# A change to a kernel

A Trainium2 kernel in raw Bass. Each change is traced through the code before it is run; then its result is given, and at the end why.

## The inputs

From the reference program:

~~~python
kernel_name = 'mk_xattn_ffn_d4_seqx_r8_4d8c52'
~~~

The reference program's inputs, by name, type and shape:

~~~text
x: float32 [2, 256, 128]
ctx_1024: float32 [2, 512, 128]
fside_BxS2_0: float32 [2, 512]
L0_xattn_w_out: float32 [128, 128]
L0_xattn_b_out: float32 [128]
L0_ffn_Wg: float32 [128, 8]
L0_ffn_alpha: float32 [8]
L0_ffn_ln_w: float32 [8, 128]
L0_ffn_ln_b: float32 [8, 128]
L0_ffn_fc1_w: float32 [8, 128, 512]
L0_ffn_fc1_b: float32 [8, 512]
L0_ffn_fc2_w: float32 [8, 512, 128]
L0_ffn_fc2_b: float32 [8, 128]
L1_xattn_Wq: float32 [128, 128]
L1_xattn_bq: float32 [128]
L1_xattn_Wk: float32 [128, 128]
L1_xattn_bk: float32 [128]
L1_xattn_Wv: float32 [128, 128]
L1_xattn_bv: float32 [128]
L1_xattn_Wo: float32 [128, 128]
L1_xattn_bo: float32 [128]
L1_ffn_index_b: int32 [256]
L1_ffn_index_t: int32 [256]
L1_ffn_sw1: float32 [64, 128]
L1_ffn_sb1: float32 [64]
L1_ffn_sw2: float32 [64, 128]
L1_ffn_sb2: float32 [64]
L1_ffn_sw3: float32 [128, 64]
L1_ffn_sb3: float32 [128]
L1_ffn_s_ln_g: float32 [64]
L1_ffn_s_ln_b: float32 [64]
L1_ffn_sg_w: float32 [1, 128]
L1_ffn_sg_b: float32 [1]
L1_ffn_eg_w: float32 [8, 128]
L1_ffn_eg_b: float32 [8]
L1_ffn_exp_bias: float32 [8]
L1_ffn_ew1: float32 [8, 64, 128]
L1_ffn_eb1: float32 [8, 64]
L1_ffn_ew2: float32 [8, 64, 128]
L1_ffn_eb2: float32 [8, 64]
L1_ffn_ew3: float32 [8, 128, 64]
L1_ffn_eb3: float32 [8, 128]
L1_ffn_sel_ln_g: float32 [64]
L1_ffn_sel_ln_b: float32 [64]
L2_xattn_Wq: float32 [128, 128]
L2_xattn_Wk: float32 [128, 128]
L2_xattn_Wv: float32 [128, 128]
L2_ffn_clip_x: float32 [1]
L2_ffn_clip_down: float32 [1]
L2_ffn_w_gate: float32 [352, 128]
L2_ffn_w_up: float32 [352, 128]
L2_ffn_w_down: float32 [128, 352]
L3_xattn_Wq: float32 [128, 16, 64]
L3_xattn_bq: float32 [16, 64]
L3_xattn_Wk: float32 [128, 16, 64]
L3_xattn_bk: float32 [16, 64]
L3_xattn_Wv: float32 [128, 16, 64]
L3_xattn_bv: float32 [16, 64]
L3_xattn_Wo: float32 [16, 64, 128]
L3_xattn_bo: float32 [128]
L3_ffn_ln1_w: float32 [128]
L3_ffn_ln2_w: float32 [128]
L3_ffn_wqkv: float32 [192, 128]
L3_ffn_wo: float32 [128, 128]
L3_ffn_gate_w: float32 [8, 128]
L3_ffn_w13: float32 [8, 512, 128]
L3_ffn_w2: float32 [8, 128, 256]
~~~

## The kernel

This version passes the check below. Parts that the changes do not touch are left out, as marked.

~~~python
from contextlib import ExitStack
import numpy as np
import concourse.bass as bass
from concourse import mybir
F32 = mybir.dt.float32
BF16 = mybir.dt.bfloat16
I32 = mybir.dt.int32
U32 = mybir.dt.uint32
ALU = mybir.AluOpType
ACT = mybir.ActivationFunctionType
AX_X = mybir.AxisListType.X
ABSMAX = bass.bass_isa.ReduceOp.absmax
P = 128
NT = 4
T = NT * P
B = 2
SQ = T // B
SK = 512
NK = B * SK
KT = NK // P
H = 16
HD = 8
# ... lines 23 to 28 stand in the diff
F0 = 512
H1 = 64
NU = E + 1
# ... lines 32 to 36 left out
EPS = 1e-5
ROUND = 1.5 * 2.0 ** 23
# ... lines 39 to 47 stand in the diff
W_C = dict(w12=NU * P, w3=5 * P)
W_D = dict(wg1=NU, wq2=P, wk2=P, wv2=P, wqkv=192, wo3f=P,
           gate3=E, wo3=8 * P)
def columns(widths):
    at, out = 0, {}
# ... lines 53 to 56 left out
def mega_kernel(nc, d, out_dram):
    ctx = ExitStack()
    with ctx:
        def sb(name, shape, dt=F32):
            return ctx.enter_context(nc.sbuf_tensor(name, shape, dt))
# ... lines 62 to 67 left out
        const_t, C = pack("const_t", CONST)
        cols_t, CB = pack("cols_t", COLS)
        rows_t, RB = pack("rows_t", ROWS)
        wa_t, WA = pack("wa_t", W_A)
        wb_t, WB = pack("wb_t", W_B)
        wd_t, WD = pack("wd_t", W_D)
        Kst = sb("Kst", [P, H, NK], BF16)
        Qst = sb("Qst", [P, H, T], BF16)
        REP = sb("REP", [P, 4 * H * PAD], BF16)
        REPv = REP[:, :].rearrange("p (t h r) -> p t h r", t=4, h=H)
        VX = sb("VX", [P, 8192])
        Vaug = VX[:, 0:4096].rearrange("p (k h w) -> p k h w", k=KT, h=H)
        w12 = VX[:, 4096:4096 + NU * P]
# ... lines 81 to 86 stand in the diff
        fc2 = FC[:, 4096:8192].rearrange("p (e c n) -> p e c n", e=E, c=4)
        Q3 = FC[:, 0:4096].rearrange("p (r t) -> p r t", r=8)
# ... lines 89 to 114 left out
        K4 = FC[:, 6144:7168].bitcast(BF16).rearrange("p (h t) -> p h t", h=KV3)
# ... lines 116 to 124 left out
        xn = sb("xn", [P, NT, P])
        scr = sb("scr", [P, 4 * T])
        lnT = scr[:, 0:T]
        zT = scr[:, T:2 * T]
        Onat = scr[:, 2 * T:3 * T].rearrange("p (t n) -> p t n", t=NT)
# ... lines 130 to 136 stand in the diff
        identb = sb("identb", [P, P], BF16)
        maskb = sb("maskb", [P, 2, P], BF16)
        onesel = sb("onesel", [P, 4, P], BF16)
# ... lines 140 to 148 left out
        warmth = sb("warmth", [P, 2])
# ... lines 150 to 164 left out
        ps = ctx.enter_context(nc.psum_tensor("ps", [P, 8, 512], F32))
        def bank(b, n=1):
            return ps[:, b:b + n, :].rearrange("p b n -> p (b n)")
        def bankb(b):
            return ps[:, b, :].bitcast(BF16)
# ... lines 170 to 180 stand in the diff
            kv2_ready kv2_read q2_ready q2_read s2_ready nm2_ready p2_ready p2_turned pt2_ready
# ... lines 182 to 186 left out
            stored""".split()
        S = {n: sem(n) for n in names}
# ... lines 189 to 197 stand in the diff
        lots_till = []
        for n, (_, _, heads) in enumerate(tiles):
# ... lines 200 to 237 stand in the diff
            i.then_inc(done, 1)
        def spread_and_stack(eng, to_spread, to_stack):
            odd, done = (1, s.stack_act) if eng is nc.scalar else (0, s.stack_dve)
            def stack_lots(tile):
                for n, (tl, h0, nh) in enumerate(lots):
                    if tl == tile and n % 2 == odd:
                        eng.wait_ge(s.rep_turned, n + 1)
                        stack_copy(eng, n, tl, h0, nh).then_inc(done, 1)
            behind = list(to_stack)
            for n in to_spread:
                spread(eng, n)
                while behind and behind[0] <= n - 2:
# ... lines 250 to 255 stand in the diff
        LAG = 2
# ... lines 257 to 261 left out
        def pair3(n):
            g, c, qt = n // 4, n // 2 % 2, n % 2
            b, h0 = group_heads(2, g)
# ... lines 265 to 267 left out
        def add_expert(dve, e, count, b0, y_base=0):
# ... lines 269 to 272 left out
            for t in range(NT):
                i = dve.scalar_tensor_tensor(out=x[:, t, :], in0=y[:, t, :], scalar=comb[:, t, e:e + 1],
                                             in1=x[:, t, :], op0=ALU.mult, op1=ALU.add)
# ... lines 276 to 290 stand in the diff
            sp.dma_start(w12, d["w12"]).then_inc(s.ld_w12, 16)
            sp.dma_start(w3s, d["w3s"]).then_inc(s.ld_w3s, 16)
            sp.dma_start(b12, d["b12"]).then_inc(s.ld_b12, 16)
# ... lines 294 to 302 stand in the diff
            sp.dma_start(w2e, d["w2e"]).then_inc(s.ld_w2e, 16)
            sp.wait_ge(s.y_added, 2 * E)
            sp.dma_start(out_dram, x[:, :, :]).then_inc(s.stored, 16)
            sp.wait_ge(s.stored, 16)
        @block.gpsimd
        def _(pool):
            chain = [0]
            def link(ins):
# ... lines 311 to 341 stand in the diff
                link(pool.tensor_tensor(V3[:, k, :], V3[:, k, :], RB["bv3"], ALU.add))
                pool.tensor_scalar(V3[:, k, :], V3[:, k, :], CB["maskk"][:, k:k + 1], None, ALU.mult)\
# ... lines 344 to 368 left out
            rstd_of(9)
# ... lines 370 to 376 stand in the diff
        def _(act):
            def ln_out(k):
                act.wait_ge(s.xn_turned, TURNS.index(k) + 1)
                dst = zT if k == 2 else lnT
                if k in (9, 10):
                    w = CB["rms1"] if k == 9 else CB["rms2"]
                    act.activation(dst[:, :], bank(0), ACT.Copy, scale=w).then_inc(s.lnT_ready, 1)
                else:
                    act.copy(dst[:, :], bank(0)).then_inc(s.lnT_ready, 1)
            def attention(a):
                scale = SCALES[a]
                for step in range(G + 5):
                    g = step - 2
                    n_units = (UNIT[a + 1] - UNIT[a]) // G
                    for part in range(2):
                        if 0 <= g < G:
                            for u in range(part * n_units // 2, (part + 1) * n_units // 2):
                                n = UNIT[a] + g * n_units + u
                                act.wait_ge(s.st_ready, n + 1)
# ... lines 396 to 401 left out
                        if part == 0 and 0 <= step - 1 < G:
                            m = groups(a, step - 1)
# ... lines 404 to 411 stand in the diff
                        act.wait_ge(s.pv_ready, m + 1)
# ... lines 413 to 418 left out
            def queries3(r):
                act.wait_ge(s.q3_ready, r + 1)
                act.activation(Q3[:, r, :], bank(O_BANKS[r % 2]), ACT.Identity,
                               bias=bq3s[:, r:r + 1], scale=float(DH3) ** -0.5).then_inc(s.q3_out, 1)
            def attention3():
                for n in range(PAIRS3 + LAG):
                    m = n - LAG
                    for half in range(2):
# ... lines 427 to 436 left out
                        if n < PAIRS3:
# ... lines 438 to 441 left out
                            act.activation(P3[:, i % 8, :], bank(S_BANKS[n % 2][half]), ACT.Exp,
                                           bias=nm3[:, i % 8:i % 8 + 1],
# ... lines 444 to 446 left out
            def onat_out(n):
# ... lines 448 to 455 stand in the diff
            onat_out(0)
            act.wait_ge(s.ld_cols, 16)
# ... lines 458 to 461 left out
            for e in range(E):
                for c in range(4):
                    n = 4 * e + c
                    act.wait_ge(s.h_ready, n + 1)
                    if e >= 2:
# ... lines 467 to 479 stand in the diff
            ln_out(4)
            act.wait_ge(s.logit_ready, 2)
# ... lines 482 to 488 left out
            def values3(n0, n1):
                for n in range(n0, n1):
                    k, half = n // 2, n % 2
                    act.wait_ge(s.v3_ready, n + 1)
                    act.copy(V3[:, k, half * 512:(half + 1) * 512], bank(v3_bank(n))).then_inc(s.v3_act, 1)
# ... lines 494 to 501 left out
            act.activation(rstd[:, 0:NT * NU], ve[:, 0:NT * NU], ACT.Sqrt).then_inc(s.std1_ready, 1)
            values3(9, 12)
            for n in range(4):
# ... lines 505 to 507 left out
                act.copy(to, bank(6 + n % 2)).then_inc(s.kv2_read, 1)
# ... lines 509 to 541 left out
            act.copy(xqT[:, :], bankb(0)[:, 0:T]).then_inc(s.xqT_ready, 1)
# ... lines 543 to 554 left out
            queries3(1)
# ... lines 556 to 562 stand in the diff
            for e in range(E):
                for c in range(2):
                    act.wait_ge(s.h_ready, 4 * E + 4 * e + c + 1)
                    if 2 * e + c >= 2:
                        act.wait_ge(s.hd_ready, E + 2 * e + c - 1)
# ... lines 568 to 572 left out
        def _(dve):
            chain = [0]
            def link(ins):
                chain[0] += 1
                ins.then_inc(s.dve_done, 1)
                dve.wait_ge(s.dve_done, chain[0])
            told = {}
            def signal(ins, name):
                told[name] = told.get(name, 0) + 1
# ... lines 582 to 587 stand in the diff
                link(i)
                for t in range(NT):
                    i = dve.bn_aggr(mv[:, t, :], st6[:, t, :])
# ... lines 591 to 599 stand in the diff
                i.then_inc(s.xn_ready, 1)
            def rms_normalise(k):
                for t in range(NT):
                    i = dve.tensor_tensor_reduce(out=rest[:, t * P:(t + 1) * P], in0=x[:, t, :],
                                                 in1=x[:, t, :], scale=1.0 / P, scalar=0.0, op0=ALU.mult,
                                                 op1=ALU.add, accum_out=mv[:, t, 1:2])
                i.then_inc(s.var_ready, 1)
                dve.wait_ge(s.rstd_ready, k + 1)
# ... lines 608 to 619 stand in the diff
                signal(dve.tensor_copy(parts[:, 1, at:at + n], r), 'parts_ready')
                link(dve.tensor_tensor(r, r, parts[:, 1, at:at + n], ALU.subtract))
                signal(dve.tensor_copy(parts[:, 2, at:at + n], r), 'parts_ready')
# ... lines 623 to 723 left out
            def mix(j0, j1):
                for j, w in ((0, j0), (1, j1)):
                    i = dve.tensor_tensor(oh[:, j, :, :], oh[:, j, :, :],
# ... lines 727 to 751 stand in the diff
            project(0)
            normalise(1)
            dve.wait_ge(s.xn_ready, 2)
            normalise(2)
            dve.wait_ge(s.ld_cols, 16)
            dve.wait_ge(s.logit_ready, 1)
# ... lines 758 to 785 left out
            def hidden_input(e):
                if e >= 2:
# ... lines 788 to 830 stand in the diff
                i = dve.tensor_reduce(qs[:, 32 + 3 * m:35 + 3 * m],
# ... lines 832 to 840 left out
            dve.wait_ge(s.logit_ready, 2)
# ... lines 842 to 910 left out
                dve.tensor_scalar(ZT[:, r, :], bank(r), CB["gcol"][:, r:r + 1], None, ALU.mult)\
# ... lines 912 to 975 left out
            signal(dve.tensor_scalar(bq3s[:, :], CB["bq3"], float(DH3) ** -0.5, None, ALU.mult), 'bq3_ready')
# ... lines 977 to 985 left out
            dve.wait_ge(s.xn_ready, 9)
# ... lines 987 to 991 left out
            for pair in range(2):
# ... lines 993 to 1008 left out
                link(dve.tensor_tensor(q2, q2, qrot[:, 2 * pair:2 * pair + 2, :], ALU.add))
# ... lines 1010 to 1017 stand in the diff
            dve.wait_ge(s.xn_ready, 11)
            link(dve.tensor_tensor(x_f, x_f, zT, ALU.add))
            def route():
                dve.wait_ge(s.logit_ready, 3)
# ... lines 1022 to 1037 left out
            for e in range(E):
                for c in range(2):
# ... lines 1040 to 1043 left out
                    dve.tensor_tensor(actT[:, e % 2, c, :], SG[:, c, :], bank(2 + c), ALU.mult)\
                        .then_inc(s.hd_ready, 1)
# ... lines 1046 to 1051 left out
        def _(pe):
            ident = C["ident"]
            def turn_xn(k):
                pe.wait_ge(s.xn_ready, k + 1)
                for t in range(NT):
                    i = pe.transpose(bank(0)[:, t * P:(t + 1) * P], xn[:, t, :], ident)
                i.then_inc(s.xn_turned, 1)
            def stack(tile_range):
                for n, (tl, h0, nh) in enumerate(lots):
                    if tl not in tile_range:
                        continue
# ... lines 1063 to 1076 stand in the diff
                    if n >= 2:
# ... lines 1078 to 1084 stand in the diff
                            o = bank(n % 2)[:, c * P:(c + 1) * P]
                            pe.matmul(o, Qst[0:PAD, h0 + c, b * SQ:b * SQ + P], K4[0:PAD, h0 // 4, b * SQ:b * SQ + P],
# ... lines 1087 to 1096 left out
            def scores_exp(a, g, part):
                b, h0 = group_heads(a, g)
                n_units = (UNIT[a + 1] - UNIT[a]) // G
                pe.wait_ge(s.mrow_ready, groups(a, g) + 1)
                for u in range(part * n_units // 4, (part + 1) * n_units // 4):
# ... lines 1102 to 1105 left out
                    if a < 2:
                        h = h0 + u
# ... lines 1108 to 1114 stand in the diff
                            ok = o[:, c * SQ:(c + 2) * SQ].rearrange("p (c q) -> p c q", c=2)
                            pe.matmul(ok, K4[0:PAD, h0 // 4, b * SQ:b * SQ + P],
                                      Qst[0:PAD, h0 + c:h0 + c + 2, b * SQ:(b + 1) * SQ], start=True, stop=False)
# ... lines 1118 to 1123 left out
                    else:
                        ok = o[:, 0:512].rearrange("p (c q) -> p c q", c=4)
# ... lines 1126 to 1132 left out
                    i.then_inc(s.st_ready, 1)
            def turn_max(a, g):
# ... lines 1135 to 1139 left out
                if n and (back >= 0 or g == 0):
                    pe.wait_ge(s.o_ready, a * G + back + 1 if g else a * G)
# ... lines 1142 to 1249 left out
            def project(n, a, w):
                pe.wait_ge(s.o_ready, (a + 1) * G)
# ... lines 1252 to 1258 left out
            def project3():
                for t in range(NT):
                    pe.wait_ge(s.o3_ready, G // 2 if t < 2 else G)
# ... lines 1262 to 1266 left out
            def values3(n0, n1):
                for n in range(n0, n1):
                    if n >= 3:
                        pe.wait_ge(s.v3_act, n - 2 if n < 14 else n - 1)
# ... lines 1271 to 1280 stand in the diff
            turn_xn(1)
# ... lines 1282 to 1285 left out
            i.then_inc(s.logit_ready, 1)
            turn_xn(2)
            pe.wait_ge(s.ld_cols, 16)
            pe.wait_ge(s.ld_fc1, 16)
            pe.wait_ge(s.ld_fc2, 16)
            pe.wait_ge(s.lnT_ready, 2)
            def expert_up(e):
                pe.wait_ge(s.hd_ready, e + 1)
# ... lines 1294 to 1298 left out
            def expert_down(e):
# ... lines 1300 to 1305 left out
                                      fc2[:, e, c, :], start=(c == 0), stop=(c == 3))
# ... lines 1307 to 1320 stand in the diff
                    pe.wait_ge(s.comb_ready, 1)
                    for t in range(NT):
                        i = pe.transpose(bank(7)[0:E, t * P:(t + 1) * P], comb[:, t, 0:E], ident)
# ... lines 1324 to 1348 stand in the diff
            pe.wait_ge(s.lnT_ready, 4)
# ... lines 1350 to 1355 left out
            i.then_inc(s.logit_ready, 1)
# ... lines 1357 to 1364 left out
            pe.wait_ge(s.comb_ready, 2)
            for t in range(NT):
                i = pe.transpose(bank(6)[0:NU, t * P:(t + 1) * P], comb[:, t, :], ident)
            i.then_inc(s.comb_turned, 1)
# ... lines 1369 to 1375 left out
            pe.wait_ge(s.combT_ready, 2)
# ... lines 1377 to 1486 left out
            for pair in range(2):
                for j in range(2):
                    t = 2 * pair + j
# ... lines 1490 to 1497 stand in the diff
            pe.wait_ge(s.lnT_ready, 8)
            pe.wait_ge(s.ld_w13, 16)
            pe.wait_ge(s.ld_w2e, 16)
            def up3(e):
                for c in range(4):
                    if e:
                        if c < 2:
                            pe.wait_ge(s.act_ready, 4 * E + 2 * (e - 1) + c + 1)
                        else:
                            pe.wait_ge(s.hd_ready, E + 2 * (e - 1) + c - 1)
                    pe.matmul(bank(c), w13[:, e, c * P:(c + 1) * P], lnT[:, :], start=True, stop=True)\
                        .then_inc(s.h_ready, 1)
            def down3(e):
                pe.wait_ge(s.hd_ready, E + 2 * e + 2)
# ... lines 1512 to 1522 left out
            i.then_inc(s.logit_ready, 1)
# ... lines 1524 to 1527 left out
def kernel(**inputs):
# ... lines 1529 to 1537 left out
    def row(v):
        return np.broadcast_to(v.reshape(1, -1), (P, v.size))
# ... lines 1540 to 1546 left out
    const = pack(CONST, dict(
        ident=np.eye(P, dtype=f32), mask_n=np.where(i[None, :] > i[:, None], f32(NEG), f32(0)),
        mask_t=np.where(i[:, None] > i[None, :], f32(NEG), f32(0)), cos=np.cos(angle), sin=np.sin(angle) * sign,
        tokpos=np.stack([i, i + P], 1).astype(f32), eidx=row(np.arange(E, dtype=f32))))
    sel = np.zeros((4 * NPART, H, NK), bfloat16)
    onesel = np.zeros((P, 4, P), bfloat16)
# ... lines 1553 to 1556 left out
    gcol = np.stack([np.concatenate([g, g])] * 4 + [np.concatenate([a["L1_ffn_s_ln_g"], np.ones(H1, f32)])], 1)
    bsel = np.zeros((P, 5, NU), f32)
    for u in range(NU):
        bsel[H1 * (u % 2):H1 * (u % 2 + 1), u // 2, u] = lb if u < E else a["L1_ffn_s_ln_b"]
# ... lines 1561 to 1571 stand in the diff
    b1 = np.concatenate([a["L1_ffn_eb1"], a["L1_ffn_sb1"][None]], 0)
# ... lines 1573 to 1612 left out
~~~

## The check

Each version is built for the chip and then run in the instruction-level simulator with its race detector on. The run must end, and the outputs must be finite and agree with the reference within bounds. A version can fail by a data race, a semaphore race, a deadlock, NaN or inf, wrong values, a read of memory that it has not written, or a refusal by the build. The simulator fills memory that was never written with NaN and refuses most reads of bytes that still belong to an earlier tile.

## Change 1, to the kernel above

~~~diff
--- before.py
+++ after.py
@@ -23,6 +23,9 @@
 NPART = 3
 PAD = 96
 MROW = PAD + 4 * NPART
+PROWS = NPART * HD
+MAXR = 4 * NPART
+ROWS_A = MAXR + NPART * PROWS
 VW = 32
 G = 8
 E = 8
@@ -39,9 +42,9 @@
 QMAX = 127.0
 NEG = -1e30
 CONST = dict(ident=P, mask_n=P, mask_t=P, cos=NT * HD, sin=NT * HD, tokpos=2, eidx=E)
-COLS = dict(ln0_w=E, ln0_b=E, fc1_b=E * 4, gcol=5, bq3=8, bk3=8, rms1=1, rms2=1, maskk=KT,
+COLS = dict(ln0_w=E, ln0_b=E, fc1_b=E * 4, gcol=5, bq3=8, bk3=8, rms1=1, rms2=1, bq1=1, bk1=1, maskk=KT,
             bsel=5 * NU, fc2_b=P, b9=P)
-ROWS = dict(bo0=P, alpha=E, bq1=P, bk1=P, bv1=P, bo1=P, gb=NU, ebias=E, bo3=P,
+ROWS = dict(bo0=P, alpha=E, bv1=P, bo1=P, gb=NU, ebias=E, bo3=P,
             clip=2, bv3=1024)
 W_A = dict(wo0=P, wg0=E)
 W_B = dict(wq1=P, wk1=P, wv1=P, wo1=P)
@@ -81,6 +84,8 @@
         b12 = VX[:, 5888:5888 + NU * P]
         w3s = VX[:, 5248:5248 + 5 * P].rearrange("p (u n) -> p u n", u=5)
         K3 = VX[:, :].rearrange("p (r k) -> p r k", r=8)
+        Kparts = REP[:, 0:NPART * NK].rearrange("p (i k) -> p i k", i=NPART)
+        Qparts = REP[:, NPART * NK:NPART * (NK + T)].rearrange("p (i t) -> p i t", i=NPART)
         V3 = Kst[:, :, :].rearrange("p h k -> p (h k)").bitcast(F32).rearrange("p (k n) -> p k n", k=KT)
         FC = sb("FC", [P, 8192])
         fc1 = FC[:, 0:4096].rearrange("p (e f) -> p e f", e=E)
@@ -130,7 +135,9 @@
         OT = scr[:, 3 * T:4 * T]
         P3 = Qst[:, :, :].rearrange("p h t -> p (h t)").bitcast(F32).rearrange("p (s k) -> p s k", s=8)
         OT3b = [OT3, scr[:, :].rearrange("p (r q) -> p r q", r=8)]
-        parts = sb("parts", [P, NPART, SK + SQ], BF16)
+        parts = sb("parts", [P, NPART, 640], BF16)
+        Kscr = nc.dram_tensor("k_rows", (PROWS, H, NK), BF16).ap()
+        Qscr = nc.dram_tensor("q_rows", (PROWS + 2 * HD, H, T), BF16).ap()
         rest = sb("rest", [P, T])
         ctxT = sb("ctxT", [P, NK])
         CTXN = PR[:, 0:1024].rearrange("p (k n) -> p k n", k=KT)
@@ -170,11 +177,13 @@
         names = """ld_const ld_x ld_ctxT ld_ctx ld_cols ld_rows ld_sel ld_wa ld_wb ld_fc1 ld_fc2
             ld_w12 ld_w3s ld_b12 ld_w2 ld_wd ld_w3 ld_idx ld_w13 ld_w2e
             dve_done pool_done setup_dve setup_pool
+            masks_ready k_split q_split k0_stored0 k0_stored1 q0_stored0 q0_stored1 k1_stored0 k1_stored1 q1_stored0 q1_stored1
+            k0_loaded0 k0_loaded1 q0_loaded0 q0_loaded1 k1_loaded0 k1_loaded1 q1_loaded0 q1_loaded1 rows_zero
             parts_ready rep_dve rep_act rep_pool rep_turned stack_dve stack_act
             var_ready rstd_ready xn_ready xn_turned lnT_ready
             smax_ready smax_read m_ready m_turned mrow_ready st_ready p_ready pv_ready ot_ready
             ot_turned o_ready onat_turned onatT_ready proj_ready x_ready
-            kv1_ready kv1_read logit_ready comb_ready comb_turned combT_ready hd_ready
+            k1_ready k1_read v1_ready v1_read logit_ready comb_ready comb_turned combT_ready hd_ready
             h_ready act_ready y_ready y_added gate_exp gate_diff
             u_ready hh_ready silu_ready c_ready sq_ready var1_ready std1_ready z_ready z_turned zT_dve zT_act
             b9_ready b9_read
@@ -189,9 +198,6 @@
         s = type("Sems", (), S)
         block = ctx.enter_context(nc.Block())
         tiles = []
-        for b in range(B):
-            tiles += [("k", t, H) for t in range(4 * b, 4 * b + 4)] + [("q", t, H) for t in range(2 * b, 2 * b + 2)]
-        tiles += [("k", t, H) for t in range(KT)] + [("Q", t, H) for t in range(NT)]
         for t in range(NT):
             tiles += [("4", t, KV3), ("r", t, H)]
         lots = []
@@ -200,38 +206,33 @@
             for h in range(0, heads, 8):
                 lots.append((n, h, min(8, heads)))
             lots_till.append(len(lots))
-        PARTS_TILL = [n for n in range(4) for _ in range(2 if n % 2 else 4)] + [*range(4, 12)] + [12] * 4 \
-            + [13] * 4 + [14] * 4
-        OLD_TILES = [0, 0, 4, 6] + [10] * 4 + [13, 14, 15, 16] + [20, 24, 24]
-        PHASE_TILES = [range(0, 12), range(12, 24), range(24, 32)]
+        ROPE_TILES = range(0, 8)
         def stacked(eng, till_tile):
             n = lots_till[till_tile]
             eng.wait_ge(s.stack_dve, (n + 1) // 2)
             eng.wait_ge(s.stack_act, n // 2)
         MAXB = [0, 64, 128, 128 + 24]
         UNIT = [0, 32, 64, 64 + 16]
-        TURNS = [1, 2, 3, 4, 5, 7, 9, 10]
-        K1 = range(12, 20)
-        K1_LOTS = range(24, 40)
+        TURNS = [0, 1, 2, 3, 4, 5, 7, 9, 10]
         def lot_bank(n):
-            return 6 + n % 2 if n in K1_LOTS else 3 + n % 4
+            return 3 + n % 4
         def groups(a, g):
             return a * G + g
         def stack_copy(eng, n, tl, h0, nh):
             kind, t, _ = tiles[tl]
-            dst = {"k": Kst, "q": Qst, "Q": Qst, "r": Qst, "4": K4}[kind]
+            dst = {"r": Qst, "4": K4}[kind]
             src = bankb(lot_bank(n))[0:PAD, 0:nh * P].rearrange("p (h t) -> p h t", h=nh)
             to = dst[0:PAD, h0:h0 + nh, t * P:(t + 1) * P]
             return eng.tensor_copy(to, src) if eng is nc.vector else eng.copy(to, src)
         def spread(eng, n):
             kind, t, heads = tiles[n]
             j, done = {nc.gpsimd: (0, s.rep_pool), nc.scalar: (1, s.rep_act), nc.vector: (2, s.rep_dve)}[eng]
-            at = {"k": P * (t % 4), "q": SK + P * (t % 2), "Q": P * t, "4": 160 * t + P, "r": 160 * t}[kind]
-            eng.wait_ge(s.parts_ready, NPART * PARTS_TILL[n] + j + 1)
+            at = {"4": 160 * t + P, "r": 160 * t}[kind]
+            eng.wait_ge(s.parts_ready, NPART * (n // 4) + j + 1)
             if n >= 4:
                 eng.wait_ge(s.rep_turned, lots_till[n - 4])
             v = REPv[:, n % 4, 0:heads, 0:72].rearrange("p h (i j c) -> p h i j c", i=3, j=3)
-            to = v[:, :, j, :, :] if kind in "qQr" else v[:, :, :, j, :]
+            to = v[:, :, j, :, :] if kind == "r" else v[:, :, :, j, :]
             src = parts[:, j, at:at + heads * HD].rearrange("p (h o c) -> p h o c", h=heads, o=1)\
                 .to_broadcast([P, heads, 3, HD])
             i = eng.copy(to, src) if eng is nc.scalar else eng.tensor_copy(to, src)
@@ -250,6 +251,7 @@
                     stack_lots(behind.pop(0))
             for tile in behind:
                 stack_lots(tile)
+        MROW0 = [0, 0, PAD]
         SCALES = [float(P) ** -0.5, float(HD) ** -0.5, float(HD) ** -0.5]
         PAIRS3 = H // 2 * 2 * B
         S_BANKS, T_BANKS, O_BANKS = ((0, 1), (2, 3)), (4, 5), (6, 7)
@@ -276,15 +278,45 @@
             i.then_inc(s.y_added, 1)
         @block.sync
         def _(sp):
+            def store_keys(phase, b):
+                for i in range(NPART):
+                    sp.wait_ge(s.k_split, NPART * (2 * phase + b) + i + 1)
+                    sp.dma_start(Kscr[HD * i:HD * (i + 1), :, b * SK:(b + 1) * SK].rearrange("c h k -> h c k"),
+                                 Kparts[:, i, b * SK:(b + 1) * SK]).then_inc(S[f"k{phase}_stored{b}"], 16)
+            def load_keys(phase, b):
+                sp.wait_ge(S[f"k{phase}_stored{b}"], 16 * NPART)
+                for a in range(NPART):
+                    sp.dma_start(Kst[MAXR + PROWS * a:MAXR + PROWS * (a + 1), :, b * SK:(b + 1) * SK],
+                                 Kscr[:, :, b * SK:(b + 1) * SK]).then_inc(S[f"k{phase}_loaded{b}"], 16)
+            def store_queries(phase, b):
+                for i in range(NPART):
+                    sp.wait_ge(s.q_split, NPART * (2 * phase + b) + i + 1)
+                    for at in ((i, i + NPART) if i < 2 else (i,)):
+                        sp.dma_start(Qscr[HD * at:HD * (at + 1), :, b * SQ:(b + 1) * SQ].rearrange("c h k -> h c k"),
+                                     Qparts[:, i, b * SQ:(b + 1) * SQ]).then_inc(S[f"q{phase}_stored{b}"], 16)
+            def load_queries(phase, b):
+                sp.wait_ge(S[f"q{phase}_stored{b}"], 16 * (NPART + 2))
+                for a in range(NPART):
+                    sp.dma_start(Qst[MAXR + PROWS * a:MAXR + PROWS * (a + 1), :, b * SQ:(b + 1) * SQ],
+                                 Qscr[HD * a:HD * a + PROWS, :, b * SQ:(b + 1) * SQ])\
+                        .then_inc(S[f"q{phase}_loaded{b}"], 16)
+            sp.dma_start(x[:, :, :], d["x"]).then_inc(s.ld_x, 16)
+            sp.dma_start(ctxT[:, :], d["ctxT"]).then_inc(s.ld_ctxT, 16)
             sp.dma_start(const_t[:, :], d["const"]).then_inc(s.ld_const, 16)
-            sp.dma_start(x[:, :, :], d["x"]).then_inc(s.ld_x, 16)
+            sp.dma_start(Kst[0:MAXR, :, :], d["sel"]).then_inc(s.ld_sel, 16)
             sp.dma_start(CTXN, d["ctx"]).then_inc(s.ld_ctx, 16)
+            store_keys(0, 0)
+            store_keys(0, 1)
+            load_keys(0, 0)
+            store_queries(0, 0)
+            load_queries(0, 0)
+            load_keys(0, 1)
+            store_queries(0, 1)
+            load_queries(0, 1)
             sp.dma_start(rows_t[:, :], d["rows"]).then_inc(s.ld_rows, 16)
-            sp.dma_start(Kst[PAD:MROW, :, :], d["sel"]).then_inc(s.ld_sel, 16)
             sp.dma_start(onesel[:, :, :], d["onesel"]).then_inc(s.ld_sel, 16)
             sp.dma_start(wa_t[:, :], d["w_a"]).then_inc(s.ld_wa, 16)
             sp.dma_start(cols_t[:, :], d["cols"]).then_inc(s.ld_cols, 16)
-            sp.dma_start(ctxT[:, :], d["ctxT"]).then_inc(s.ld_ctxT, 16)
             sp.dma_start(wb_t[:, :], d["w_b"]).then_inc(s.ld_wb, 16)
             sp.dma_start(fc1, d["fc1"]).then_inc(s.ld_fc1, 16)
             sp.dma_start(fc2, d["fc2"]).then_inc(s.ld_fc2, 16)
@@ -294,9 +326,15 @@
             sp.dma_start(wd_t[:, :], d["w_d"]).then_inc(s.ld_wd, 16)
             sp.wait_ge(s.pv_ready, G)
             sp.dma_start(idx, d["idx"]).then_inc(s.ld_idx, 16)
+            for b in range(B):
+                store_keys(1, b)
+            for b in range(B):
+                load_keys(1, b)
             sp.wait_ge(s.y_ready, E + 1)
             sp.dma_start(w2_t, d["w_2"]).then_inc(s.ld_w2, 16)
-            sp.wait_ge(s.rep_turned, lots_till[PHASE_TILES[1][-1]])
+            for b in range(B):
+                store_queries(1, b)
+                load_queries(1, b)
             sp.dma_start(W3, d["w3"]).then_inc(s.ld_w3, 16)
             sp.wait_ge(s.pv3_ready, G)
             sp.dma_start(w13, d["w13"]).then_inc(s.ld_w13, 16)
@@ -311,31 +349,33 @@
                 chain[0] += 1
                 ins.then_inc(s.pool_done, 1)
                 pool.wait_ge(s.pool_done, chain[0])
+            def clear_max_rows():
+                pool.memset(Qst[0:MAXR, :, :].rearrange("p h t -> p (h t)").bitcast(F32), 0.0)\
+                    .then_inc(s.rows_zero, 1)
             pool.memset(nhalf[:, :], -0.5).then_inc(s.setup_pool, 1)
-            pool.memset(VX[:, 0:4096], 0.0).then_inc(s.setup_pool, 1)
-            pool.wait_ge(s.setup_pool, 2)
-            pool.memset(Vaug[:, :, :, HD:HD + 1], 1.0).then_inc(s.setup_pool, 1)
+            clear_max_rows()
+            pool.wait_ge(s.setup_pool, 1)
             def rstd_of(k):
                 pool.wait_ge(s.var_ready, k + 1)
                 link(pool.tensor_scalar(ve[:, 0:NT], mv[:, :, 1], EPS, None, ALU.add))
                 pool.tensor_tensor(rstd[:, 0:NT], ve[:, 0:NT], nhalf[:, 0:NT], ALU.pow)\
                     .then_inc(s.rstd_ready, 1)
-            pool.wait_ge(s.setup_dve, 1)
-            spread(pool, 0)
-            spread(pool, 1)
             rstd_of(0)
-            for n in range(2, 12):
-                spread(pool, n)
+            pool.wait_ge(s.ld_const, 16)
+            pool.tensor_copy(identb[:, :], C["ident"]).then_inc(s.masks_ready, 1)
+            pool.memset(VX[:, 0:4096], 0.0).then_inc(s.setup_pool, 1)
+            pool.wait_ge(s.setup_pool, 2)
+            pool.memset(Vaug[:, :, :, HD:HD + 1], 1.0).then_inc(s.setup_pool, 1)
+            pool.tensor_copy(maskb[:, 0, :], C["mask_n"]).then_inc(s.masks_ready, 1)
+            pool.tensor_copy(maskb[:, 1, :], C["mask_t"]).then_inc(s.masks_ready, 1)
             pool.wait_ge(s.ld_ctx, 16)
             pool.tensor_copy(Vaug[:, :, :, 0:HD], CTXN.rearrange("p k (h c) -> p k h c", h=H))\
                 .then_inc(s.setup_pool, 1)
             rstd_of(1)
             rstd_of(2)
-            for n in K1:
-                spread(pool, n)
+            pool.wait_ge(s.st_ready, UNIT[1])
+            clear_max_rows()
             rstd_of(3)
-            for n in PHASE_TILES[1][8:12]:
-                spread(pool, n)
             rstd_of(4)
             def bias_values(k):
                 pool.wait_ge(s.v3_act, 2 * k + 2)
@@ -370,7 +410,7 @@
             pool.wait_ge(s.proj_ready, 3)
             pool.memset(REP[:, :].bitcast(F32), 0.0).then_inc(s.setup_pool, 1)
             pool.wait_ge(s.setup_pool, 5)
-            for n in PHASE_TILES[2]:
+            for n in ROPE_TILES:
                 spread(pool, n)
             rstd_of(10)
         @block.scalar
@@ -404,8 +444,8 @@
                             gg = step - 1
                             act.wait_ge(s.m_turned, m + 1)
                             b, h0 = group_heads(a, gg)
-                            act.copy(Qst[PAD:MROW, h0:h0 + 4, b * SQ:(b + 1) * SQ],
-                                     bankb(2)[0:12, 0:SQ].unsqueeze(1).to_broadcast([12, 4, SQ]))\
+                            act.copy(Qst[MROW0[a]:MROW0[a] + MAXR, h0:h0 + 4, b * SQ:(b + 1) * SQ],
+                                     bankb(2)[0:MAXR, 0:SQ].unsqueeze(1).to_broadcast([MAXR, 4, SQ]))\
                                .then_inc(s.mrow_ready, 1)
                     if 0 <= step - 3 < G:
                         m = groups(a, step - 3)
@@ -448,8 +488,6 @@
                 act.wait_ge(s.onat_turned, n + 1)
                 act.copy(OT[:, :], bank(0)).then_inc(s.onatT_ready, 1)
             act.wait_ge(s.setup_dve, 1)
-            for b in range(B):
-                spread_and_stack(act, range(6 * b, 6 * b + 6), range(6 * b, 6 * b + 6))
             warm(ACT.Exp)
             act.wait_ge(s.setup_pool, 4)
             attention(0)
@@ -467,13 +505,7 @@
                         act.wait_ge(s.y_ready, e - 1)
                     act.activation(actT[:, e % 2, c, :], bank(c), ACT.Gelu_apprx_tanh,
                                    bias=CB["fc1_b"][:, n:n + 1]).then_inc(s.act_ready, 1)
-                if e >= 1:
-                    spread_and_stack(act, [K1[e - 1]], [])
-                if e >= 2:
-                    spread_and_stack(act, [], [K1[e - 2]])
-            spread_and_stack(act, [K1[E - 1]], K1[E - 2:E])
             ln_out(3)
-            spread_and_stack(act, PHASE_TILES[1][8:12], PHASE_TILES[1][8:12])
             warm(ACT.Exp)
             attention(1)
             onat_out(1)
@@ -556,7 +588,7 @@
             attention3()
             ln_out(9)
             act.wait_ge(s.setup_pool, 5)
-            spread_and_stack(act, PHASE_TILES[2], PHASE_TILES[2])
+            spread_and_stack(act, ROPE_TILES, ROPE_TILES)
             attention(2)
             onat_out(2)
             ln_out(10)
@@ -582,6 +614,9 @@
                 ins.then_inc(S[name], 1)
                 dve.wait_ge(S[name], told[name])
             def normalise(k, to=xn, keep=None):
+                variances(k, keep)
+                normalised(k, to)
+            def variances(k, keep=None):
                 src = xn if k == 2 else x
                 for t in range(NT):
                     i = dve.bn_stats(st6[:, t, :], src[:, t, :])
@@ -591,9 +626,11 @@
                 i.then_inc(s.var_ready, 1)
                 if keep is not None:
                     link(dve.tensor_copy(keep, x[:, :, :].rearrange("p t n -> p (t n)")))
+            def normalised(k, to=xn):
+                src = xn if k == 2 else x
                 dve.wait_ge(s.rstd_ready, k + 1)
                 if k == 2:
-                    dve.wait_ge(s.xn_turned, 1)
+                    dve.wait_ge(s.xn_turned, 2)
                 for t in range(NT):
                     i = dve.tensor_scalar(to[:, t, :], src[:, t, :], mv[:, t, 0:1], rstd[:, t:t + 1],
                                           ALU.subtract, ALU.mult)
@@ -608,12 +645,20 @@
                 for t in range(NT):
                     i = dve.tensor_scalar(xn[:, t, :], x[:, t, :], rstd[:, t:t + 1], None, ALU.mult)
                 i.then_inc(s.xn_ready, 1)
-            splits = [0]
+            def split_rows(to, src, r, bias, done):
+                def less(part):
+                    if bias is None:
+                        return dve.tensor_tensor(r, src, part, ALU.subtract)
+                    return dve.scalar_tensor_tensor(out=r, in0=src, scalar=bias, in1=part, op0=ALU.add,
+                                                    op1=ALU.subtract)
+                first = dve.tensor_copy(to[:, 0, :], src) if bias is None else \
+                    dve.tensor_scalar(to[:, 0, :], src, bias, None, ALU.add)
+                signal(first, done)
+                link(less(to[:, 0, :]))
+                signal(dve.tensor_copy(to[:, 1, :], r), done)
+                link(dve.tensor_tensor(r, r, to[:, 1, :], ALU.subtract))
+                signal(dve.tensor_copy(to[:, 2, :], r), done)
             def split(src, at, n):
-                if OLD_TILES[splits[0]]:
-                    dve.wait_ge(s.rep_pool, OLD_TILES[splits[0]])
-                    dve.wait_ge(s.rep_act, OLD_TILES[splits[0]])
-                splits[0] += 1
                 r = rest[:, 0:n]
                 signal(dve.tensor_copy(parts[:, 0, at:at + n], src), 'parts_ready')
                 link(dve.tensor_tensor(r, src, parts[:, 0, at:at + n], ALU.subtract))
@@ -727,25 +772,18 @@
                                           gt[:, :, w:w + 1].to_broadcast([P, NT, E]), ALU.mult)
                 link(i)
                 link(dve.tensor_tensor(comb[:, :, 0:E], oh[:, 0, :, :], oh[:, 1, :, :], ALU.add))
-            dve.memset(warmth[:, :], 0.0)
-            dve.memset(REP[:, :].bitcast(F32), 0.0).then_inc(s.setup_dve, 1)
-            dve.wait_ge(s.setup_dve, 1)
-            dve.wait_ge(s.ld_const, 16)
-            dve.tensor_copy(identb[:, :], C["ident"]).then_inc(s.setup_dve, 1)
-            dve.tensor_copy(maskb[:, 0, :], C["mask_n"]).then_inc(s.setup_dve, 1)
-            dve.tensor_copy(maskb[:, 1, :], C["mask_t"]).then_inc(s.setup_dve, 1)
+            dve.memset(warmth[:, :], 0.0).then_inc(s.setup_dve, 1)
             xn_f = xn[:, :, :].rearrange("p t n -> p (t n)")
+            dve.wait_ge(s.ld_x, 16)
+            variances(0)
+            dve.wait_ge(s.ld_ctxT, 16)
+            split_rows(Kparts[:, :, 0:SK], ctxT[:, 0:SK], rest[:, 0:SK], None, 'k_split')
+            normalised(0)
+            split_rows(Kparts[:, :, SK:NK], ctxT[:, SK:NK], rest[:, 0:SK], None, 'k_split')
+            dve.wait_ge(s.xn_turned, 1)
             for b in range(B):
-                dve.wait_ge(s.ld_ctx, 16)
-                split(CTXN[:, 4 * b:4 * b + 4, :].rearrange("p k n -> p (k n)"), 0, SK)
-                spread_and_stack(dve, range(6 * b, 6 * b + 2), range(0))
-                if b == 0:
-                    dve.wait_ge(s.ld_x, 16)
-                    normalise(0)
-                    dve.wait_ge(s.xn_ready, 1)
-                spread_and_stack(dve, range(6 * b + 2, 6 * b + 4), range(6 * b, 6 * b + 2))
-                split(xn_f[:, b * SQ:(b + 1) * SQ], SK, SQ)
-                spread_and_stack(dve, range(6 * b + 4, 6 * b + 6), range(6 * b + 2, 6 * b + 6))
+                split_rows(Qparts[:, :, b * SQ:(b + 1) * SQ], bank(0)[:, b * SQ:(b + 1) * SQ], rest[:, 0:SQ], None,
+                           'q_split')
             dve.wait_ge(s.ld_rows, 16)
             add_row("bo0")
             attention(0)
@@ -788,43 +826,42 @@
                     dve.wait_ge(s.h_ready, 4 * (e - 1))
                 dve.tensor_scalar(hdT[:, e % 2, :], zT[:, :], CB["ln0_w"][:, e:e + 1],
                                   CB["ln0_b"][:, e:e + 1], ALU.mult, ALU.add).then_inc(s.hd_ready, 1)
-            def keys_values(t):
-                dve.wait_ge(s.kv1_ready, t + 1)
-                kv = bank(6)
-                dve.tensor_tensor(Vaug[:, t, :, 0:HD], kv[:, P:2 * P].rearrange("p (h c) -> p h c", h=H),
-                                  RB["bv1"].rearrange("p (h c) -> p h c", h=H), ALU.add)
-                signal(dve.tensor_tensor(Onat[:, t % 4, :], kv[:, 0:P], RB["bk1"], ALU.add), 'kv1_read')
-                split(Onat[:, t % 4, :], P * (t % 4), P)
-                spread_and_stack(dve, [K1[t]], [])
+            def keys1(b):
+                dve.wait_ge(s.k1_ready, b + 1)
+                dve.wait_ge(S[f"k0_stored{b}"], 16 * NPART)
+                split_rows(Kparts[:, :, b * SK:(b + 1) * SK], bank(6), rest[:, 0:SK], CB["bk1"], 'k_split')
+            def values1(b):
+                dve.wait_ge(s.v1_ready, b + 1)
+                dve.tensor_tensor(Vaug[:, 4 * b:4 * b + 4, :, 0:HD],
+                                  bank(6).rearrange("p (k h c) -> p k h c", k=4, h=H),
+                                  RB["bv1"].rearrange("p (h c) -> p h c", h=H).unsqueeze(1).to_broadcast([P, 4, H, HD]),
+                                  ALU.add).then_inc(s.v1_read, 1)
             hidden_input(0)
             for e in range(E):
                 if e == 2:
                     dve.wait_ge(s.comb_turned, 1)
                     dve.tensor_copy(combT[0:E, :], bank(7)[0:E, :]).then_inc(s.combT_ready, 1)
-                if e >= 1:
-                    keys_values(e - 1)
                 if e + 1 < E:
                     hidden_input(e + 1)
                 if e >= 1:
                     add_expert(dve, e - 1, e - 1, 4)
-                if e >= 2:
-                    spread_and_stack(dve, [], [K1[e - 2]])
-                if e == 4:
+                if e in (2, 3):
+                    keys1(e - 2)
+                if e in (4, 5):
+                    values1(e - 4)
+                if e == 6:
                     indexed_tokens()
-            keys_values(E - 1)
             add_expert(dve, E - 1, E - 1, 4)
-            spread_and_stack(dve, [], [K1[E - 2]])
             dve.wait_ge(s.y_ready, E + 1)
             dve.wait_ge(s.y_added, E)
             signal(dve.tensor_tensor(x[:, :, :], x[:, :, :], bank(3).rearrange("p (t n) -> p t n", t=NT),
                                    ALU.add), 'x_ready')
             normalise(3)
-            spread_and_stack(dve, [], [K1[E - 1]])
             dve.wait_ge(s.q2_ready, 1)
-            link(dve.tensor_tensor(Onat[:, :, :], bank(2).rearrange("p (t n) -> p t n", t=NT),
-                                   RB["bq1"].unsqueeze(1).to_broadcast([P, NT, P]), ALU.add))
-            split(Onat.rearrange("p t n -> p (t n)"), 0, T)
-            spread_and_stack(dve, PHASE_TILES[1][8:12], PHASE_TILES[1][8:12])
+            for b in range(B):
+                dve.wait_ge(S[f"q0_stored{b}"], 16 * (NPART + 2))
+                split_rows(Qparts[:, :, b * SQ:(b + 1) * SQ], bank(2)[:, b * SQ:(b + 1) * SQ], rest[:, 0:SQ],
+                           CB["bq1"], 'q_split')
             add_row("bo1")
             dve.wait_ge(s.ld_w2, 16)
             for m, name in enumerate(("gate2", "up2")):
@@ -1010,8 +1047,8 @@
                 split(q2.rearrange("p t n -> p (t n)"), 320 * pair, 320)
                 if pair == 0:
                     dve.wait_ge(s.setup_pool, 5)
-                    spread_and_stack(dve, PHASE_TILES[2][0:4], [])
-            spread_and_stack(dve, PHASE_TILES[2][4:8], PHASE_TILES[2])
+                    spread_and_stack(dve, ROPE_TILES[0:4], [])
+            spread_and_stack(dve, ROPE_TILES[4:8], ROPE_TILES)
             attention(2)
             project(3, last=False)
             rms_normalise(10)
@@ -1063,14 +1100,16 @@
                     for spread_by in (s.rep_dve, s.rep_act, s.rep_pool):
                         pe.wait_ge(spread_by, tl + 1)
                     if n >= 4:
-                        back = 2 if n in K1_LOTS else 4
-                        pe.wait_ge(s.stack_act if n % 2 else s.stack_dve, (n - back) // 2 + 1)
+                        pe.wait_ge(s.stack_act if n % 2 else s.stack_dve, (n - 4) // 2 + 1)
                     for h in range(nh):
                         i = pe.transpose(bankb(lot_bank(n))[0:PAD, h * P:(h + 1) * P],
                                          REPv[:, tl % 4, h0 + h, :], identb[:, :])
                     i.then_inc(s.rep_turned, 1)
             def scores_max(a, g, part):
                 b, h0 = group_heads(a, g)
+                if a < 2 and g in (0, G // 2) and part == 0:
+                    pe.wait_ge(S[f"k{a}_loaded{b}"], 16 * NPART)
+                    pe.wait_ge(S[f"q{a}_loaded{b}"], 16 * NPART)
                 n_banks = (MAXB[a + 1] - MAXB[a]) // G
                 for u in range(part * n_banks // 4, (part + 1) * n_banks // 4):
                     n = MAXB[a] + g * n_banks + u
@@ -1078,7 +1117,7 @@
                         pe.wait_ge(s.smax_read, n - 1)
                     if a < 2:
                         q0, h = b * SQ + (u // 4) * P, h0 + u % 4
-                        i = pe.matmul(bank(n % 2), Qst[0:PAD, h, q0:q0 + P], Kst[0:PAD, h, b * SK:(b + 1) * SK],
+                        i = pe.matmul(bank(n % 2), Qst[0:ROWS_A, h, q0:q0 + P], Kst[0:ROWS_A, h, b * SK:(b + 1) * SK],
                                       start=True, stop=True)
                     elif u == 0:
                         for c in range(4):
@@ -1108,7 +1147,7 @@
                         for k in range(4):
                             k0 = b * SK + k * P
                             ok = o[:, k * SQ:(k + 1) * SQ]
-                            i = pe.matmul(ok, Kst[0:MROW, h, k0:k0 + P], Qst[0:MROW, h, b * SQ:(b + 1) * SQ],
+                            i = pe.matmul(ok, Kst[0:ROWS_A, h, k0:k0 + P], Qst[0:ROWS_A, h, b * SQ:(b + 1) * SQ],
                                           start=True, stop=True)
                     elif u == 0:
                         for c in range(0, 4, 2):
@@ -1271,10 +1310,12 @@
                     pe.matmul(bank(v3_bank(n)), ctxT[:, (n // 2) * P:(n // 2 + 1) * P],
                               W3[:, 2, (n % 2) * 512:(n % 2 + 1) * 512], start=True, stop=True)\
                         .then_inc(s.v3_ready, 1)
-            pe.wait_ge(s.setup_dve, 4)
-            stack(PHASE_TILES[0])
-            stacked(pe, PHASE_TILES[0][-1])
-            pe.wait_ge(s.ld_sel, 32)
+            pe.wait_ge(s.ld_const, 16)
+            turn_xn(0)
+            pe.wait_ge(s.q_split, B * NPART)
+            pe.wait_ge(s.ld_sel, 16)
+            pe.wait_ge(s.rows_zero, 1)
+            pe.wait_ge(s.masks_ready, 1)
             attention(0)
             pe.wait_ge(s.ld_wa, 16)
             project(0, 0, WA["wo0"])
@@ -1307,14 +1348,20 @@
                 i.then_inc(s.y_ready, 1)
             pe.wait_ge(s.ld_wb, 16)
             pe.wait_ge(s.ld_ctxT, 16)
-            def keys_values(t):
-                if t >= 2:
-                    pe.wait_ge(s.stack_dve, lots_till[K1[t - 2]] // 2)
-                if t:
-                    pe.wait_ge(s.kv1_read, t)
-                pe.matmul(bank(6)[:, 0:P], ctxT[:, t * P:(t + 1) * P], WB["wk1"], start=True, stop=True)
-                pe.matmul(bank(6)[:, P:2 * P], ctxT[:, t * P:(t + 1) * P], WB["wv1"],
-                          start=True, stop=True).then_inc(s.kv1_ready, 1)
+            def keys1(b):
+                if b:
+                    pe.wait_ge(s.k_split, NPART * (B + 1))
+                pe.matmul(bank(6), WB["wk1"], ctxT[:, b * SK:(b + 1) * SK], start=True, stop=True)\
+                    .then_inc(s.k1_ready, 1)
+            def values1(b):
+                if b:
+                    pe.wait_ge(s.v1_read, b)
+                else:
+                    pe.wait_ge(s.k_split, NPART * 2 * B)
+                for k in range(4):
+                    i = pe.matmul(bank(6)[:, k * P:(k + 1) * P], ctxT[:, (4 * b + k) * P:(4 * b + k + 1) * P],
+                                  WB["wv1"], start=True, stop=True)
+                i.then_inc(s.v1_ready, 1)
             expert_up(0)
             for e in range(E):
                 if e == 1:
@@ -1324,25 +1371,22 @@
                     i.then_inc(s.comb_turned, 1)
                 if e + 1 < E:
                     expert_up(e + 1)
-                keys_values(e)
                 expert_down(e)
-                if e:
-                    pe.wait_ge(s.combT_ready, 1)
-                    pe.wait_ge(s.kv1_read, e + 1)
-                    stack(K1[e - 1:e])
+                if e in (1, 2):
+                    keys1(e - 1)
+                if e in (3, 4):
+                    values1(e - 3)
+            pe.wait_ge(s.combT_ready, 1)
             for t in range(NT):
                 i = pe.matmul(bank(3)[:, t * P:(t + 1) * P], combT[0:E, t * P:(t + 1) * P],
                               CB["fc2_b"][0:E, :], start=True, stop=True)
             i.then_inc(s.y_ready, 1)
-            stack(K1[E - 1:E])
             turn_xn(3)
             pe.wait_ge(s.lnT_ready, 3)
-            for t in range(NT):
-                i = pe.matmul(bank(2)[:, t * P:(t + 1) * P], lnT[:, t * P:(t + 1) * P], WB["wq1"],
-                              start=True, stop=True)
-            i.then_inc(s.q2_ready, 1)
-            stack(PHASE_TILES[1][8:12])
-            stacked(pe, PHASE_TILES[1][-1])
+            pe.matmul(bank(2), WB["wq1"], lnT[:, :], start=True, stop=True).then_inc(s.q2_ready, 1)
+            pe.wait_ge(s.q_split, 2 * B * NPART)
+            pe.wait_ge(s.rows_zero, 2)
+            pe.wait_ge(s.v1_read, B)
             attention(1)
             project(1, 1, WB["wo1"])
             turn_xn(4)
@@ -1490,8 +1534,10 @@
                     i = pe.matmul(bank(1 + pair)[:, 192 * j:192 * (j + 1)], lnT[:, t * P:(t + 1) * P],
                                   WD["wqkv"], start=True, stop=True)
                 i.then_inc(s.qkv_ready, 1)
-            stack(PHASE_TILES[2])
-            stacked(pe, PHASE_TILES[2][-1])
+            stack(ROPE_TILES)
+            stacked(pe, ROPE_TILES[-1])
+            pe.wait_ge(s.masks_ready, 3)
+            pe.wait_ge(s.ld_sel, 32)
             attention(2)
             project(3, 2, WD["wo3f"])
             turn_xn(10)
@@ -1561,11 +1607,10 @@
     cols = pack(COLS, dict(
         ln0_w=a["L0_ffn_ln_w"].T, ln0_b=a["L0_ffn_ln_b"].T, fc1_b=chunks(a["L0_ffn_fc1_b"]), gcol=gcol,
         bq3=a["L3_xattn_bq"].reshape(8, P).T, bk3=a["L3_xattn_bk"].reshape(8, P).T,
-        rms1=a["L3_ffn_ln1_w"], rms2=a["L3_ffn_ln2_w"], maskk=a["fside_BxS2_0"].reshape(KT, P).T, bsel=bsel,
+        rms1=a["L3_ffn_ln1_w"], rms2=a["L3_ffn_ln2_w"], bq1=a["L1_xattn_bq"], bk1=a["L1_xattn_bk"], maskk=a["fside_BxS2_0"].reshape(KT, P).T, bsel=bsel,
         fc2_b=on_top(a["L0_ffn_fc2_b"]), b9=on_top(np.concatenate([a["L1_ffn_eb3"], a["L1_ffn_sb3"][None]], 0))))
     rows = pack(ROWS, dict(
-        bo0=row(a["L0_xattn_b_out"]), alpha=row(a["L0_ffn_alpha"]), bq1=row(a["L1_xattn_bq"]),
-        bk1=row(a["L1_xattn_bk"]), bv1=row(a["L1_xattn_bv"]), bo1=row(a["L1_xattn_bo"]),
+        bo0=row(a["L0_xattn_b_out"]), alpha=row(a["L0_ffn_alpha"]), bv1=row(a["L1_xattn_bv"]), bo1=row(a["L1_xattn_bo"]),
         gb=row(np.concatenate([a["L1_ffn_eg_b"], a["L1_ffn_sg_b"]])), ebias=row(a["L1_ffn_exp_bias"]),
         bo3=row(a["L3_xattn_bo"]), clip=row(np.concatenate([a["L2_ffn_clip_x"], a["L2_ffn_clip_down"]])),
         bv3=row(a["L3_xattn_bv"])))
~~~

### Trace

1. Inventory, in the diff's order.
- Constants: PROWS=24, MAXR=12, ROWS_A=12+72=84.
- COLS and ROWS: bq1 and bk1 move from rows to columns.
- Views: Kparts and Qparts over REP.
- `parts` goes from 768 to 640 columns; DRAM scratch Kscr and Qscr.
- New semaphores: masks_ready, k_split, q_split, stored and loaded ones per phase and batch, rows_zero, k1/v1.
- Tiles are only the eight rope ones; TURNS gains 0; MROW0 is new.
- Sync: stores, loads, sel to Kst[0:12], new order.
- Pool: clear_max_rows, masks, no early spreads.
- Scalar: mrow goes to MROW0, early spreads go.
- Vector: variances/normalised, split_rows, keys1, values1.
- PE: loaded waits, 84-row matmuls, turn_xn(0), keys1/values1, split waits on ld_sel (16, then 32).
- Host: columns.

2. Sizes. REP has 4*16*96=6144 bf16. Kparts takes 3*1024=3072 and Qparts 3*512=1536, ending at 4608. In `parts`, the last rope slice is 480+128+32=640, and `split(..., 320*pair, 320)` ends at 640. Kst and Qst rows 12+24a give 12..36, 36..60, 60..84. All fit.

3. Do the operand rows give all nine products? Qscr rows hold parts 0,1,2,0,1 because `(i, i + NPART)` for i<2 fills slots 3 and 4. Load a takes slots a..a+2: (0,1,2), (1,2,0), (2,0,1). K is always (0,1,2). Every pair occurs once. Store order "c h k -> h c k" matches partition h*8+c, though (16,8,512) meets [128,512]. The element counts agree; whether the builder accepts unequal shapes is not printed.

4. Rows 0..11 in both matmuls: K has sel, Q must be zero for scores_max. The first clear gives rows_zero=1 and PE waits for it. Group g's max rows reach only its own heads and batch, after its own maxima. Phase 1: pool waits `st_ready, UNIT[1]`=32, four units for each of eight groups; each unit's PE work followed mrow_ready, so the ACT writes are in. PE then waits rows_zero 2 before attention(1). Closed by that wait.

5. Startup. Sync issues x, ctxT, const, sel, ctx, then waits k_split 1..3. Vector does variances(0), split of the first 512 keys (k_split 3), then waits rstd_ready, which pool supplies after var_ready 1. Then xn_ready, k_split 4..6, PE's turn_xn(0) with ld_const in, xn_turned 1, q_split 6. Each store reaches its count, and ld_rows comes only after loads that Vector does not wait for. No cycle.

6. Bank 0: Vector reads it for q_split; PE waits `s.q_split, B * NPART`=6 before attention(0). xn: DVE had xn_turned 1 before normalise(1). normalise(2) now waits 2, the count after turn_xn(1). ln_out(1) waits index 1 plus 1 = 2. These agree. Left-out waits on xn_turned cannot be judged.

7. setup_pool: nhalf 1, VX 2, ones 3, ctx 4, REP memset 5. Waits at 1, 2, 4, 5 agree. identb is masks_ready 1; pool engine increments follow in order. maskb is needed in attention(2), behind 3. Scalar's setup_dve wait is 1 and warmth gives it.

8. Expert loop. PE e=1 writes bank 6 for keys1(0). Vector e=2 splits it: k_split 7..9. PE e=2 keys1(1) waits 9; Vector had to pass hidden_input(3) and add_expert(1), both fed by earlier PE work. Vector e=3 reaches 12, which PE e=3 values1(0) waits for. Vector e=4 gives v1_read 1, PE e=4 values1(1) waits 1, Vector e=5 gives 2. Attention(1) waits 2. No cycle, no bank 6 overlap. combT_ready is now waited for before the fc2_b matmul.

9. Reuse of buffers. Kparts is rewritten behind `k0_stored{b}` at 48 and Qparts behind 80=16*5, both full totals. Kscr rewritten by store_keys(1): k_split 7 follows k1_ready, which follows PE's k0_loaded waits of 48. Kst reloads come after phase 0's PE reads by the same chain. Qscr and Qst follow it too: q_split 7 comes after q2_ready. W3 is issued after load_queries has waited for its stores, so REP is free. Bank 2 is guarded by q_split 12.

10. Legality: scalar_tensor_tensor has PSUM in0 and SBUF in1, one PSUM tensor. values1 takes bank 6 and an SBUF row; Vaug's k and h steps are 512 and 32, so they merge. cols is in long before bk1 is read. The DMA last dims are contiguous.

11. Rope: eight tiles, split 0 for tiles 0..3, matching `NPART * (n // 4)`. Twelve lots, banks 3..6, each reused after the stack of n-4. REP is zeroed behind setup_pool 5, which all three spreading engines wait for.

12. DMA semaphores with partial waits. Each stored and loaded semaphore is waited for at its full total: 48 or 80. ld_sel differs. Two DMAs raise it: `Kst[0:MAXR, :, :], d["sel"]` and `onesel[:, :, :], d["onesel"]`, 16 each. PE now does `pe.wait_ge(s.ld_sel, 16)` before attention(0). Which increments can meet it? Is the onesel DMA held until sel has landed? Sync waits k0_stored, k_split, q0_stored, never ld_sel. Does PE's wait come before onesel's issue by some edge? Sync needs q_split and the stored semaphores, none raised after PE's ld_sel wait.

13. So no wait on ld_sel holds onesel back while PE waits. The Trainium skill, on why a DMA increments by 16, says that two DMAs in flight sharing one semaphore let a wait for the first pass on the second's early engine increments, and that completion is not FIFO per issuing engine. With 12 partitions, sel also runs on fewer engines than 128-row onesel. The 16 can be made of onesel's increments in place of sel's. The former wait was for 32 and had no such choice. In likely timing sel lands early, so values would be right; the fault is the unordered semaphore.

14. Weighing. Buffers, banks and counts close; the riskiest data access, the Kscr round trip, is closed by the full stored counts. The open place is ld_sel at 16, met at the first attention. Remaining doubt lies in whether the detector treats two DMAs of one issuing engine as ordered, and in the unequal DMA shapes. The forecast is a semaphore race on ld_sel.

Verdict before the run: it fails with a semaphore race (chance of passing: 42 in 100).

### Result

The version failed with a semaphore race.

~~~text
SemaphoreRace: SP (I-102) increments semaphore 106:ld_sel from 16 to 32 and is not ordered after PE (I-3141)'s wait for it >= 16, which can be met by SP (I-55) (incremented it to 16) and also by this update: on hardware the wait may pass after either.
~~~

## Trying a fix

Steps 12 and 13 found this fault. SP (I-102) is the onesel DMA taking 106:ld_sel from 16 to 32, SP (I-55) the sel DMA, PE (I-3141) the wait before attention(0). Ordering onesel's issue behind sel's full 16 suffices and leaves the total at 32.

~~~diff
--- before.py
+++ after.py
@@ -315,4 +315,5 @@
             load_queries(0, 1)
             sp.dma_start(rows_t[:, :], d["rows"]).then_inc(s.ld_rows, 16)
+            sp.wait_ge(s.ld_sel, 16)
             sp.dma_start(onesel[:, :, :], d["onesel"]).then_inc(s.ld_sel, 16)
             sp.dma_start(wa_t[:, :], d["w_a"]).then_inc(s.ld_wa, 16)
~~~

Once sync waits for 16, only the sel DMA can supply it, so every onesel increment follows those that PE counts. Sel is issued long before and waits for nothing later, so no cycle arises, and the later wait for 32 still holds. No semaphore or memory is added. The other new semaphores are waited for at full totals or rise in engine order. The remaining risk is a second fault behind the first, such as in a left-out line or in wrong values. Chance of passing: 77 in 100.

The patched version passed the check.

The pass confirms that holding onesel's issue until `ld_sel` has reached 16 removes the reported race and leaves no other fault that the check finds; the patched version was not run on a chip. The patch cures the fault and keeps the early PE wait. It gives up the freedom to issue onesel, and the loads behind it on sync, while sel is in flight. A semaphore for onesel alone would avoid that extra order.

## Why change 1 failed

The deciding rule is the one on waits for at least a count: an increment that the wait did not count is safe when it is ordered after the wait, or after the increments that the wait counted. Here it was ordered after neither. Before the change, PE waited for 32, the full total of the same two DMAs, so no increment was left uncounted.

The trace in hindsight. Steps 12 and 13 decided it and hold. Recounted without a difference: REP use 4608 of 6144, stored totals 48 and 80, k_split 9 and 12, q_split 6 and 12, setup_pool 1 to 5, twelve rope lots, 32 units. The result settles that one issuing engine alone does not make the checker treat two DMAs as ordered on a shared semaphore. The patched version keeps the DMA between (16,8,512) and [128,512], so the build accepts the unequal shapes and that doubt from step 3 closes. Step 6 left waits on `xn_turned` in omitted lines open; the pass covers them in the simulator only.

To carry over. When a change replaces a wait for the full total of a semaphore shared by several DMAs with an earlier wait for part of it, check that the later DMA cannot be issued until that wait has passed or the increments that it counts have all arrived, or that each DMA has its own semaphore.
